# Graph attention layer with layer norm and routed mixture-of-experts feed-forward network

A Trainium2 kernel in raw Bass, and a series of changes to it. Each change is traced through the code, then its result is given.

The kernel first runs ten chunks of five 125-node blocks through the four slots of `tr`. The sync queue loads `x`, the vector and scalar queues normalise the rows, the tensor queue turns them and forms dot products, and the sync queue stores finished rows to `table`. Meanwhile weights are staged in `w_staged`, two experts per batch, and split into `HI` and `LO` parts. Afterwards 25 groups of two blocks load edges, gather `table` rows into `rows`, form the attention result and run eight experts over three layers in a software-pipelined timetable. Every order between queues comes from an explicit semaphore count; within the vector queue `v.drain()` separates dependent steps.

## The inputs

The reference program's inputs, by name, type and shape:

~~~text
x: float32 [6250, 256]
src: int32 [100000]
dst: int32 [100000]
edge_attr_64: float32 [100000, 64]
L0_gnn_W: float32 [256, 256]
L0_gnn_A: float32 [1, 576]
L0_ffn_Wr: float32 [256, 8]
L0_ffn_br: float32 [8]
L0_ffn_W1: float32 [8, 256, 256]
L0_ffn_b1: float32 [8, 256]
L0_ffn_g1: float32 [8, 256]
L0_ffn_be1: float32 [8, 256]
L0_ffn_m1: float32 [8, 256]
L0_ffn_v1: float32 [8, 256]
L0_ffn_W2: float32 [8, 256, 256]
L0_ffn_b2: float32 [8, 256]
L0_ffn_g2: float32 [8, 256]
L0_ffn_be2: float32 [8, 256]
L0_ffn_m2: float32 [8, 256]
L0_ffn_v2: float32 [8, 256]
L0_ffn_Wo: float32 [8, 256, 256]
L0_ffn_bo: float32 [8, 256]
~~~

## The kernel

This version passes the check below. Parts that the changes do not touch are left out, as marked.

~~~python
from contextlib import ExitStack
import concourse.bass as bass
from concourse import mybir
F32 = mybir.dt.float32
F32R = mybir.dt.float32r
BF16 = mybir.dt.bfloat16
I32 = mybir.dt.int32
U32 = mybir.dt.uint32
ALU = mybir.AluOpType
ACT = mybir.ActivationFunctionType
AX = mybir.AxisListType
NODES, EDGES, F, EDIM, EXPERTS = 6250, 100000, 256, 64, 8
NB = 125
NB_HALF = (NB + 1) // 2
BLOCKS = NODES // NB
GROUPS = BLOCKS // 2
TILES = 17
CAP = TILES * 128
ROW = F + 2
KC = F // 128
SPAN = 32
ROWS_D = EDGES // SPAN
PS = 125
CB = 5
CHUNKS = BLOCKS // CB
CHUNK_BUFS = 4
EVEN_BLOCKS, ODD_BLOCKS = range(0, CB, 2), range(1, CB, 2)
ALPHA, LN_EPS, BN_EPS = 0.2, 1e-5, 1e-3
FAR = 1e30
HI, LO = 0, 1
STAGED = 6
PRODUCTS = ((HI, HI), (HI, LO), (LO, HI))
NT_ROUNDS = [(0, 6), (6, 12), (12, 17)]
SLOTS = 24
FRAMES = 3
BLOCK_STEPS = {
# ... lines 37 to 40 left out
GROUP_STEPS = {
# ... lines 42 to 44 left out
AGG_PARTS = [(0, 6), (6, 12), (12, 17)]
FIRST_LAYER = {1: 32, 2: 36, 3: 40}
def timetable():
    steps, layers = {}, {}
    for name, slot in BLOCK_STEPS.items():
        for q in range(2):
            steps.setdefault(slot + q * (SLOTS // 2), []).append((name, q))
    for name, slot in GROUP_STEPS.items():
        steps.setdefault(slot, []).append((name, 0))
    for layer, slot in FIRST_LAYER.items():
        for e in range(EXPERTS):
            layers[slot + 3 * e] = (layer, e)
    return steps, layers
STEPS, LAYERS = timetable()
def gnn_ffn_program(nc, x, src, dst, edge_attr, gnn_W, gnn_A, Wr, br, W1, b1, g1, be1, m1, v1,
                    W2, b2, g2, be2, m2, v2, Wo, bo, out):
    table = nc.dram_tensor("table", (NODES, ROW), F32, kind="Internal").ap()
# ... lines 62 to 64 left out
    with ExitStack() as ctx:
        def sb(name, shape, dt=F32):
            return ctx.enter_context(nc.sbuf_tensor(name, shape, dt))
        def sem(name):
            return ctx.enter_context(nc.semaphore(name))
        def pair(name):
            return [sem(f"{name}{q}") for q in range(2)]
        def bank(name, dt=F32):
            return ctx.enter_context(nc.psum_tensor(name, [128, 2048 // (2 if dt == BF16 else 4)], dt))
# ... lines 74 to 115 left out
        TR = CHUNK_BUFS * CB * ROW
# ... lines 117 to 157 left out
        R = EXPERTS * KC
# ... lines 159 to 163 left out
        SAMPLES = EDGES // PS // SPAN
        HALF = BLOCKS * SAMPLES // 2
        below = masked_mem[0:PS, 0:HALF].bitcast(BF16).rearrange("p (b n) -> p b n", b=BLOCKS)
        window = masked_mem[0:BLOCKS, HALF:HALF + SPAN].bitcast(I32)
        in_row = masked_mem[0:BLOCKS, HALF + SPAN:HALF + 2 * SPAN]
        dst_all = mine_T.rearrange("p j e -> p (j e)")[0:PS, 0:2 * EDGES // PS].bitcast(I32)
        p_agg = bank("p_agg")
        p_nt = [bank("p_nt0", BF16), bank("p_nt1", BF16)]
        p_att = bank("p_att")
        p_mix = bank("p_mix")
        p_l1 = bank("p_l1")
        p_l2 = bank("p_l2")
        p_l3 = bank("p_l3")
        p_dots = [p_l1, p_l2]
        l_gnn = sem("l_gnn")
        l_dst = sem("l_dst")
        l_bn = sem("l_bn")
        l_small = sem("l_small")
        l_w = sem("l_w")
        w_hi_ready = sem("w_hi_ready")
        w_split = sem("w_split")
        l_x = [sem(f"l_x{k}") for k in range(CHUNK_BUFS)]
        consts_ready = sem("consts_ready")
        gwT_done = sem("gwT_done")
        u_copied = sem("u_copied")
        u_done = sem("u_done")
        gw_copied = sem("gw_copied")
        counts_ready = sem("counts_ready")
        counts_summed = sem("counts_summed")
        row_ready = sem("row_ready")
        window_loaded = sem("window_loaded")
        start_ready = sem("start_ready")
# ... lines 196 to 201 left out
        stats_ready = sem("stats_ready")
        std_ready = sem("std_ready")
        rstd_ready = sem("rstd_ready")
        table_rows = sem("table_rows")
        h_turned = sem("h_turned")
        hT_ready = pair("hT_ready")
        dotted = sem("dotted")
        dots_read = sem("dots_read")
        row_complete = sem("row_complete")
        table_stored = pair("table_stored")
        edges_loaded = pair("edges_loaded")
        x_loaded = pair("x_loaded")
        products_ready = pair("products_ready")
        gathered = pair("gathered")
        other_ready = pair("other_ready")
        nt_done = sem("nt_done")
        mine_ready = sem("mine_ready")
        half_ready = sem("half_ready")
        colmax_ready = sem("colmax_ready")
# ... lines 221 to 252 left out
        h2_full = sem("h2_full")
        h2_hi_ready = sem("h2_hi_ready")
        h2_ready = sem("h2_ready")
        l3_done = sem("l3_done")
        y_added = sem("y_added")
        out_stored = sem("out_stored")
        def wait(eng, semaphore, value):
            if not isinstance(value, int) or value > 0:
                eng.wait_ge(semaphore, value)
        def over_groups(eng, attention, experts, behind=0):
            def frame(i, ages):
                for s in range(SLOTS):
                    for age in ages:
                        if s + age * SLOTS - behind in LAYERS:
                            experts(i - age, *LAYERS[s + age * SLOTS - behind])
                    for age in ages:
                        for what, q in STEPS.get(s + age * SLOTS, []):
                            attention(i - age, what, q)
            frame(0, (0,))
            frame(1, (1, 0))
            with eng.Fori(FRAMES - 1, GROUPS) as i:
                frame(i, (2, 1, 0))
            frame(GROUPS, (2, 1))
            frame(GROUPS + 1, (2,))
        block = ctx.enter_context(nc.Block())
        @block.sync
        def _(sp):
            sp.dma_start(gw, gnn_W.rearrange("(c p) f -> p c f", p=128)).then_inc(l_gnn, 16)
            sp.dma_start(a_cols[:], gnn_A[0, 0:2 * F].rearrange("(c p) -> p c", p=128), allow_slow_non_contiguous=True).then_inc(l_gnn, 16)
            sp.dma_start(a_e[:], gnn_A[0:1, 2 * F:2 * F + EDIM].broadcast_to([128, EDIM])).then_inc(l_gnn, 16)
            def load_chunk(c):
                sp.dma_start(tr[:, c % CHUNK_BUFS, :, 0:F], x_blocks[:, c * CB:(c + 1) * CB, :]).then_inc(l_x[c % CHUNK_BUFS], 16)
            load_chunk(0)
            sp.dma_start(dst_all, dst.rearrange("(p n) -> p n", p=PS)).then_inc(l_dst, 16)
            load_chunk(1)
            load_chunk(2)
            for n, a in enumerate((b1, g1, be1, m1, v1, b2, g2, be2, m2, v2)):
                sp.dma_start(bn_in[:, n, :], a.rearrange("e (c p) -> (e c) p", p=128)).then_inc(l_bn, 16)
            sp.dma_start(wr[:], Wr.rearrange("(c p) e -> p c e", p=128)).then_inc(l_small, 16)
            sp.dma_start(br_row[:], br.rearrange("(o e) -> o e", o=1)).then_inc(l_small, 16)
            sp.dma_start(bo_sb[:], bo).then_inc(l_small, 16)
            sp.wait_ge(consts_ready, 1)
            load_chunk(3)
            for c in range(CHUNKS):
                if c < EXPERTS // 2:
                    wait(sp, w_split, c * STAGED)
                    for n in range(STAGED):
                        w, k = (W1, W2, Wo)[n % 3], n // 3
                        sp.dma_start(w_staged[:, n], w[c * 2 + k].rearrange("(c p) f -> p c f", p=128)).then_inc(l_w, 16)
                sp.wait_ge(row_complete, c + 1)
                sp.dma_start(table_blocks[:, c * CB:(c + 1) * CB, :], tr[:, c % CHUNK_BUFS]).then_inc(table_stored[c % 2], 16)
                if CHUNK_BUFS <= c + 3 < CHUNKS:
                    sp.wait_ge(table_stored[(c - 1) % 2], (c + 1) // 2 * 16)
                    load_chunk(c + 3)
            sp.wait_ge(starts_ready, 1)
            def load_edges(i, q):
                first = sp.value_load(starts[0:1, bass.ds(i * 2 + q, 1)], min_val=0, max_val=EDGES - CAP)
                for t, of in ((src_t, src), (dst_t, dst)):
                    sp.dma_start(t[:, q, :], of[bass.ds(first, CAP)].rearrange("(p j) -> p j", j=TILES)).then_inc(edges_loaded[q], 16)
                sp.dma_start(attr[:, q], edge_attr[bass.ds(first, CAP), :].rearrange("(p j) d -> p j d", j=TILES)).then_inc(edges_loaded[q], 16)
            def load_x(i, q):
                sp.dma_start(x1[:, q, :], x[bass.ds(i * (2 * NB) + q * NB, NB), :]).then_inc(x_loaded[q], 16)
            def store_out(g):
                sp.wait_ge(y_added, g * EXPERTS + EXPERTS + 1)
                sp.dma_start(out[bass.ds(g * (2 * NB), 2 * NB), :].rearrange("(q p) f -> p q f", p=NB), acc[:]).then_inc(out_stored, 16)
            def next_edges(i):
                for q in range(2):
                    sp.wait_ge(gathered[q], i * (16 * TILES))
                    sp.wait_ge(other_ready[q], i)
                    load_edges(i, q)
            def next_x(i):
                sp.wait_ge(base_ready, i)
                for q in range(2):
                    load_x(i, q)
# ... lines 327 to 337 left out
            for g in range(GROUPS - 3, GROUPS):
                store_out(g)
            sp.wait_ge(out_stored, 16 * (GROUPS + 1))
        @block.gpsimd
        def _(pool):
            nc.gpsimd.memset(ones[:], 1.0)
            nc.gpsimd.memset(ident[:], 0.0)
            nc.gpsimd.memset(eps_ln[:], LN_EPS)
            nc.gpsimd.memset(eps_bn[:], BN_EPS)
            nc.gpsimd.memset(two_blocks[:], float(2 * NB))
            for q in range(2):
                nc.gpsimd.memset(block_base[:, q:q + 1], float(NB * q - 2 * NB))
            nc.gpsimd.iota(bound_row_i[:], pattern=[[NB, BLOCKS]], base=0, channel_multiplier=0)
            nc.gpsimd.iota(bound_col_i[:], pattern=[[0, 1]], base=0, channel_multiplier=NB)
            nc.gpsimd.iota(ids_i, pattern=[[1, NB], [0, TILES]], base=0, channel_multiplier=0)
            pool.drain()
            nc.gpsimd.affine_select(out=ident[:], in_=ident[:], compare_op=ALU.not_equal, fill=1.0, base=0,
                                    pattern=[[-1, 128]], channel_multiplier=1)
            nc.gpsimd.tensor_copy(bound_row[:], bound_row_i[:])
            nc.gpsimd.tensor_copy(bound_col[:], bound_col_i[:])
            nc.gpsimd.tensor_copy(node_ids.rearrange("p n j -> p (n j)"), ids_i)
            pool.drain()
            nc.gpsimd.tensor_copy(ident_b[:], ident[:]).then_inc(consts_ready, 1)
            def split_weights(i):
                for n in range(STAGED):
                    pool.wait_ge(l_w, i * (16 * STAGED) + 16 * STAGED)
                    w, k = (w1, w2, wo)[n % 3], n // 3
                    e = bass.ds(i * (2 * KC) + k * KC, KC)
                    nc.gpsimd.tensor_copy(w[:, HI, e], w_staged[:, n]).then_inc(w_hi_ready, 1)
                    pool.wait_ge(w_hi_ready, i * STAGED + n + 1)
                    nc.gpsimd.tensor_tensor(w[:, LO, e], w_staged[:, n], w[:, HI, e].bitcast(F32), ALU.subtract).then_inc(w_split, 1)
            pool.wait_ge(row_ready, 1)
            nc.gpsimd.indirect_dma_start(window, None, dst_rows, bass.IndirectOffsetOnAxis(ap=row_i[:].bitcast(U32), axis=0)).then_inc(window_loaded, 16)
            with pool.Fori(0, EXPERTS // 2) as i:
                split_weights(i)
            pool.wait_ge(w_split, 3 * EXPERTS)
            for parity in range(2):
                pool.wait_ge(table_stored[parity], 16 * (CHUNKS // 2))
            def gather(i, q):
                wait(pool, other_ready[q], i)
                pool.wait_ge(edges_loaded[q], i * 48 + 48)
                nc.gpsimd.tensor_tensor(block_base[:, q:q + 1], block_base[:, q:q + 1], two_blocks[:], ALU.add)
                wait(pool, agg_done, i * 2 + q - 1)
                nc.gpsimd.tensor_tensor(attr[:, q], attr[:, q], a_e[:].unsqueeze(1).broadcast_to([128, TILES, EDIM]),
                                        ALU.mult).then_inc(products_ready[q], 1)
                for j in range(TILES):
                    nc.gpsimd.indirect_dma_start(
                        rows[:, q, j, :], None, table,
                        bass.IndirectOffsetOnAxis(ap=src_t[:, q, j:j + 1].bitcast(U32), axis=0)).then_inc(gathered[q], 16)
            for q in range(2):
                gather(0, q)
            with pool.Fori(1, GROUPS) as i:
                for q in range(2):
                    gather(i, q)
        @block.scalar
        def _(act):
            act.nop().then_inc(h1_ready, 1)
            act.nop().then_inc(h2_ready, 1)
            act.nop().then_inc(out_stored, 16)
            act.nop().then_inc(hT_ready[1], 1)
            act.wait_ge(consts_ready, 1)
            act.wait_ge(l_bn, 160)
            for l in range(2):
                last = nc.scalar.activation(bn_tmp[:, l, :], bn_in[:, 5 * l + 4, :], ACT.Sqrt, bias=eps_bn[0:EXPERTS * KC, :])
            last.then_inc(bn_var_ready, 1)
            def deviations(c, k):
                act.wait_ge(stats_ready, c + 1)
                nc.scalar.activation(std[:, k % 2, :], mv[:, k % 2, :, 1], ACT.Sqrt, bias=eps_ln[0:NB, :]).then_inc(std_ready, 1)
            def normalise_rows(c, k):
                act.wait_ge(rstd_ready, c + 1)
                for b in range(CB):
                    nc.scalar.activation(tr[:, k, b, 0:F], tr[:, k, b, 0:F], ACT.Identity,
                                         bias=nmr[:, k % 2, b:b + 1], scale=rstd[:, k % 2, b:b + 1]).then_inc(table_rows, 1)
            def copy_turned_rows(c):
                for n, b in enumerate(ODD_BLOCKS):
                    act.wait_ge(h_turned, c * CB + b + 1)
                    act.wait_ge(dotted, c * CB + max(b - 1, 0) + 1)
                    nc.scalar.activation(hT[:, 1], p_agg[:, 0:KC * NB], ACT.Copy).then_inc(hT_ready[1], 1)
            def over_chunks(c, k):
                if not isinstance(c, int) or c + 1 < CHUNKS:
                    normalise_rows(c + 1, (k + 1) % CHUNK_BUFS)
                copy_turned_rows(c)
                if not isinstance(c, int) or c + 2 < CHUNKS:
                    deviations(c + 2, (k + 2) % CHUNK_BUFS)
            deviations(0, 0)
            normalise_rows(0, 0)
            deviations(1, 1)
            with act.Fori(0, CHUNKS // CHUNK_BUFS) as i:
                for k in range(CHUNK_BUFS):
                    over_chunks(i * CHUNK_BUFS + k, k)
            for c in range(CHUNKS // CHUNK_BUFS * CHUNK_BUFS, CHUNKS):
                over_chunks(c, c % CHUNK_BUFS)
            def attention(i, what, q):
                b = i * 2 + q
                if what in ("nt0", "nt1", "nt2"):
                    r = int(what[2])
                    lo, hi = NT_ROUNDS[r]
                    act.wait_ge(nt_done, b * 3 + r + 1)
                    if r == 0:
                        wait(act, spread_done, b)
                    nc.scalar.activation(mine_T[:, lo:hi, :].rearrange("p j e -> p (j e)"),
                                         p_nt[(r) % 2][0:NB, 0:(hi - lo) * 128], ACT.Copy, bias=1.0, scale=-1.0).then_inc(mine_ready, 1)
                elif what == "exp":
                    act.wait_ge(score_ready, b + 1)
                    wait(act, wgt_ready, b)
                    nc.scalar.activation(ex[:], score[:], ACT.Exp).then_inc(exp_ready, 1)
                elif what == "scale":
                    act.wait_ge(den_ready, b + 1)
                    wait(act, agg_turned, b)
                    nc.scalar.activation(agg, p_agg[0:NB, 0:F], ACT.Copy, scale=den[:, 1:2]).then_inc(agg_ready, 1)
                elif what == "turned":
                    act.wait_ge(agg_turned, b + 1)
                    nc.scalar.activation(aggT.rearrange("p c n -> p (c n)"), p_mix[:, 0:KC * NB], ACT.Copy).then_inc(aggT_ready, 1)
                elif what == "std":
                    act.wait_ge(moments_ready, i + 1)
                    nc.scalar.activation(lnstd[:], lnmv[:, :, 1], ACT.Sqrt, bias=eps_ln[0:NB, :]).then_inc(lnstd_ready, 1)
                elif what == "x_hi":
                    act.wait_ge(x_turned, i + 1)
                    nc.scalar.activation(xT[:, HI].rearrange("p c n -> p (c n)"), p_mix[:, 0:KC * 2 * NB], ACT.Copy).then_inc(xT_hi_ready, 1)
                elif what == "route_exp":
                    act.wait_ge(negmax_ready, i + 1)
                    for z in range(2):
                        last = nc.scalar.activation(r_exp[:, z, :], p_mix[0:NB, z * EXPERTS:(z + 1) * EXPERTS], ACT.Exp,
                                                    bias=r_negmax[:, z:z + 1], accum_out=r_sum[:, z:z + 1])
                    last.then_inc(r_exp_ready, 1)
                elif what == "turned_w":
                    act.wait_ge(w_turned, i + 1)
                    nc.scalar.activation(r_wT, p_mix[0:EXPERTS, 0:2 * NB], ACT.Copy).then_inc(wT_ready, 1)
            def experts(g, layer, e):
                n = g * EXPERTS + e
                if layer == 3:
                    return
                done, bank_, h, full, hi_ready, lo_ready = ((l1_done, p_l1, h1, h1_full, h1_hi_ready, h1_ready),
                                                            (l2_done, p_l2, h2, h2_full, h2_hi_ready, h2_ready))[layer - 1]
                act.wait_ge(lo_ready, n + 1)
                act.wait_ge(done, n + 1)
                for m in range(KC):
                    k = e * KC + m
                    last = nc.scalar.activation(h_full[:, layer - 1, m, :], bank_[:, m * 2 * NB:(m + 1) * 2 * NB], ACT.Relu,
                                                bias=bn_cols[:, 2 * layer - 1, k:k + 1], scale=bn_cols[:, 2 * layer - 2, k:k + 1])
                last.then_inc(full, 1)
                act.wait_ge(full, n + 1)
                nc.scalar.activation(h[:, e % 2, HI], h_full[:, layer - 1], ACT.Copy).then_inc(hi_ready, 1)
            act.wait_ge(bn_cols_ready, 1)
            over_groups(act, attention, experts)
        @block.vector
        def _(v):
            V = nc.vector
            v.nop().then_inc(y_added, 1)
            V.memset(tr[:, :, :, F:F + 1], 1.0)
            v.nop().then_inc(hT_ready[0], 1)
            def stats(c, k):
                v.wait_ge(l_x[k], (c - k) * (16 // CHUNK_BUFS) + 16)
                for b in range(CB):
                    V.bn_stats(st6[:, k % 2, b, :], tr[:, k, b, 0:F])
                v.drain()
                for b in range(CB):
                    last = V.bn_aggr(mv[:, k % 2, b, :], st6[:, k % 2, b, :])
                last.then_inc(stats_ready, 1)
            def scale(c, k):
                v.wait_ge(std_ready, c + 1)
                V.reciprocal(rstd[:, k % 2, :], std[:, k % 2, :])
                v.drain()
                V.scalar_tensor_tensor(out=nmr[:, k % 2, :], in0=mv[:, k % 2, :, 0], scalar=-1.0, in1=rstd[:, k % 2, :],
                                       op0=ALU.mult, op1=ALU.mult).then_inc(rstd_ready, 1)
            def copy_turned_rows(c):
                for b in EVEN_BLOCKS:
                    v.wait_ge(h_turned, c * CB + b + 1)
                    v.wait_ge(dotted, c * CB + max(b - 1, 0) + 1)
                    V.tensor_copy(hT[:, 0], p_mix[:, 0:KC * NB]).then_inc(hT_ready[0], 1)
            def complete_rows(c, k):
                v.wait_ge(dotted, c * CB + CB + 1)
                dots = p_dots[k % 2][0:NB, 0:2 * CB].rearrange("p (b s) -> p b s", s=2)
                V.tensor_copy(tr[:, k, :, F + 1], dots[:, :, 0]).then_inc(row_complete, 1)
                V.tensor_copy(sdst[:, bass.ds(c * CB, CB)], dots[:, :, 1]).then_inc(dots_read, 1)
            def over_chunks(c, k):
                more = not isinstance(c, int) or c + 2 < CHUNKS
                if more:
                    stats(c + 2, (k + 2) % CHUNK_BUFS)
                copy_turned_rows(c)
                complete_rows(c, k)
                if more:
                    scale(c + 2, (k + 2) % CHUNK_BUFS)
            stats(0, 0)
            v.wait_ge(l_dst, 16)
            v.wait_ge(consts_ready, 1)
            V.tensor_tensor(below, dst_all.rearrange("p (n s) -> p n s", s=SPAN)[:, :, 0].unsqueeze(1).broadcast_to([PS, BLOCKS, SAMPLES]),
                            bound_row[0:PS, :].unsqueeze(2).broadcast_to([PS, BLOCKS, SAMPLES]), ALU.is_lt)
            v.drain()
            V.tensor_reduce(below_n[:], below, AX.X, ALU.add).then_inc(counts_ready, 1)
# ... lines 528 to 531 left out
            v.wait_ge(counts_summed, 1)
            V.tensor_scalar(row_f[:], p_att[0:BLOCKS, 0:1], -1.0, 0.0, ALU.add, ALU.max)
            v.drain()
            V.tensor_copy(row_i[:], row_f[:]).then_inc(row_ready, 1)
# ... lines 536 to 559 left out
            v.wait_ge(bn_turned, 1)
            V.tensor_copy(bn_cols.rearrange("p n k -> p (n k)"), p_l3[:, 0:4 * EXPERTS * KC]).then_inc(bn_cols_ready, 1)
            with v.Fori(0, CHUNKS // CHUNK_BUFS) as i:
                for k in range(CHUNK_BUFS):
# ... lines 564 to 576 left out
            def greatest(q, lo, hi):
                V.scalar_tensor_tensor(out=masked[:, 0:hi - lo], in0=other[:, q, lo:hi], scalar=-FAR,
                                       in1=t_edge[:, q, :].unsqueeze(1).broadcast_to([128, hi - lo, TILES]), op0=ALU.mult, op1=ALU.add)
                v.drain()
                return V.tensor_reduce(colmax[:, lo:hi], masked[:, 0:hi - lo], AX.X, ALU.max)
            def attention(i, what, q):
                b = i * 2 + q
                if what == "edges":
# ... lines 585 to 587 left out
                    v.drain()
                    wait(v, nt_done, (b - 1) * 3)
                    V.tensor_tensor(other[:, q], dst_l[:].unsqueeze(1).broadcast_to([128, NB, TILES]), node_ids[:],
                                    ALU.not_equal).then_inc(other_ready[q], 1)
# ... lines 592 to 600 left out
                elif what == "nodemax":
# ... lines 602 to 615 left out
                    v.drain()
                    V.tensor_tensor(node6[:, 5:6], node_t[:, 3:4], node6[:, 4:5], ALU.subtract).then_inc(node_ready, 1)
                elif what == "score":
                    v.wait_ge(spread_done, b + 1)
# ... lines 620 to 629 left out
                elif what == "weights":
                    v.wait_ge(exp_ready, b + 1)
                    wait(v, agg_turned, b)
                    V.scalar_tensor_tensor(out=wgt[:], in0=other[:, q].rearrange("p n j -> p j n"), scalar=0.0,
                                           in1=ex[:].unsqueeze(2).broadcast_to([128, TILES, NB]),
# ... lines 635 to 640 left out
                elif what == "residual":
                    v.wait_ge(projected, b + 1)
                    v.wait_ge(x_loaded[q], i * 16 + 16)
                    V.tensor_tensor(x1[:, q, :], p_mix[0:NB, F:2 * F], x1[:, q, :], ALU.add).then_inc(x1_ready, 1)
                elif what == "moments":
                    v.drain()
# ... lines 647 to 652 left out
                elif what == "normalise":
                    v.wait_ge(lnstd_ready, i + 1)
                    wait(v, x_turned, i)
                    V.reciprocal(lnr[:], lnstd[:])
                    v.drain()
# ... lines 658 to 660 left out
                elif what == "x_lo":
                    v.wait_ge(xT_hi_ready, i + 1)
                    V.tensor_tensor(xT[:, LO].rearrange("p c n -> p (c n)"), p_mix[:, 0:KC * 2 * NB],
                                    xT[:, HI].rearrange("p c n -> p (c n)").bitcast(F32), ALU.subtract).then_inc(xT_ready, 1)
                elif what == "route_max":
                    v.wait_ge(routed, i + 1)
# ... lines 667 to 675 left out
                elif what == "base":
                    v.wait_ge(bias_done, i + 1)
                    V.tensor_tensor(base[:], p_mix[0:NB, :].rearrange("p (q f) -> p q f", q=2), x1[:], ALU.add).then_inc(base_ready, 1)
            def experts(g, layer, e):
                n = g * EXPERTS + e
                if layer < 3:
                    h, hi_ready, ready = ((h1, h1_hi_ready, h1_ready), (h2, h2_hi_ready, h2_ready))[layer - 1]
                    v.wait_ge(hi_ready, n + 1)
                    V.tensor_tensor(h[:, e % 2, LO], h_full[:, layer - 1], h[:, e % 2, HI].bitcast(F32), ALU.subtract).then_inc(ready, 1)
                    return
                if e == 0:
                    v.wait_ge(out_stored, g * 16 + 16)
                    V.tensor_copy(gate[:], r_w[:])
                    v.drain()
                v.wait_ge(l3_done, n + 1)
                for z in range(2):
                    last = V.scalar_tensor_tensor(out=acc[:, z, :], in0=p_l3[0:NB, z * F:(z + 1) * F], scalar=gate[:, z, e:e + 1],
                                                  in1=(base if e == 0 else acc)[:, z, :], op0=ALU.mult, op1=ALU.add)
                last.then_inc(y_added, 1)
            over_groups(v, attention, experts, behind=1)
        @block.tensor
        def _(pe):
            T = nc.tensor
            pe.wait_ge(consts_ready, 1)
            pe.wait_ge(l_gnn, 48)
            for k in range(KC):
                for c in range(KC):
                    o = (k * KC + c) * 128
                    last = T.transpose(p_l1[:, o:o + 128], gw[:, c, k * 128:(k + 1) * 128], ident[:])
# ... lines 705 to 711 left out
            pe.wait_ge(counts_ready, 1)
            T.matmul(p_att[0:BLOCKS, 0:1], below_n[:], ones[0:PS, 0:1], start=True, stop=True).then_inc(counts_summed, 1)
            pe.wait_ge(start_ready, 1)
            T.matmul(p_att[0:1, 64:64 + BLOCKS], start_col[:], ident[0:BLOCKS, 0:BLOCKS], start=True, stop=True).then_inc(start_turned, 1)
# ... lines 716 to 723 left out
            pe.wait_ge(l_small, 48)
            pe.nop().then_inc(dotted, 1)
            pe.nop().then_inc(dots_read, 2)
            def over_chunks(c, k):
                def turn_row(b):
                    pe.wait_ge(table_rows, c * CB + b + 1)
                    pe.wait_ge(hT_ready[b % 2], c * len((EVEN_BLOCKS, ODD_BLOCKS)[b % 2]) + b // 2 + 1)
                    for f in range(KC):
                        last = T.transpose((p_mix, p_agg)[b % 2][:, f * NB:(f + 1) * NB], tr[:, k, b, f * 128:(f + 1) * 128], ident[0:NB, 0:NB])
                    last.then_inc(h_turned, 1)
                def dot_row(b):
                    pe.wait_ge(hT_ready[b % 2], c * len((EVEN_BLOCKS, ODD_BLOCKS)[b % 2]) + b // 2 + 2)
                    if b == 0:
                        pe.wait_ge(dots_read, c + 1)
                    for f in range(KC):
                        last = T.matmul(p_dots[k % 2][0:NB, 2 * b:2 * b + 2], hT[:, b % 2, f * NB:(f + 1) * NB], u_cols[:, f, :],
                                        start=(f == 0), stop=(f == KC - 1))
                    last.then_inc(dotted, 1)
                turn_row(0)
                for b in range(1, CB):
                    turn_row(b)
                    dot_row(b - 1)
                dot_row(CB - 1)
# ... lines 747 to 751 left out
            def attention(i, what, q):
                b = i * 2 + q
                if what in ("nt0", "nt1", "nt2"):
                    r = int(what[2])
                    lo, hi = NT_ROUNDS[r]
                    if r == 0:
                        pe.wait_ge(other_ready[q], i + 1)
                        wait(pe, mine_ready, b * 3)
                    if r == 2:
                        pe.wait_ge(mine_ready, b * 3 + 1)
# ... lines 762 to 764 left out
                elif what == "colmax":
                    pe.wait_ge(colmax_ready, b + 1)
                    wait(pe, score_ready, b)
                    T.transpose(p_att[0:NB, 0:128], colmax[:], ident[:]).then_inc(colmax_turned, 1)
                elif what == "spread":
# ... lines 770 to 781 left out
                elif what == "turn":
                    pe.wait_ge(agg_ready, b + 1)
                    if q == 0:
                        wait(pe, base_ready, i)
                    else:
                        pe.wait_ge(x1_ready, b)
# ... lines 788 to 803 left out
                elif what == "route":
                    pe.wait_ge(xT_ready, i + 1)
                    for z in range(2):
                        o = p_mix[0:NB, z * EXPERTS:(z + 1) * EXPERTS]
                        for c in range(KC):
                            for part in (HI, LO):
                                T.matmul(o, xT[:, part, c, z * NB:(z + 1) * NB].bitcast(F32), wr[:, c, :],
                                         start=(c == 0 and part == HI), stop=False)
                        last = T.matmul(o, ones[0:1, 0:NB], br_row[:], start=False, stop=True)
                    last.then_inc(routed, 1)
                elif what == "turn_w":
                    pe.wait_ge(r_w_ready, i + 1)
                    for z in range(2):
                        last = T.transpose(p_mix[0:EXPERTS, z * NB:(z + 1) * NB], r_w[:, z, :], ident[0:NB, 0:NB])
                    last.then_inc(w_turned, 1)
                elif what == "bias":
                    pe.wait_ge(wT_ready, i + 1)
                    for z in range(2):
                        last = T.matmul(p_mix[0:NB, z * F:(z + 1) * F], r_wT[:, z * NB:(z + 1) * NB], bo_sb[:], start=True, stop=True)
                    last.then_inc(bias_done, 1)
            def experts(g, layer, e):
                n = g * EXPERTS + e
                if layer == 1:
                    if e == 0:
                        pe.wait_ge(xT_ready, g + 1)
                        pe.wait_ge(w_split, 3 * EXPERTS)
                    pe.wait_ge(h1_ready, n + 1)
                    for m in range(KC):
                        for c in range(KC):
                            for a, b in PRODUCTS:
                                last = T.matmul(p_l1[:, m * 2 * NB:(m + 1) * 2 * NB], w1[:, a, e * KC + c, m * 128:(m + 1) * 128], xT[:, b, c, :],
                                                start=(c == 0 and (a, b) == PRODUCTS[0]), stop=(c == KC - 1 and (a, b) == PRODUCTS[-1]))
                    last.then_inc(l1_done, 1)
                elif layer == 2:
                    pe.wait_ge(h2_ready, n + 1)
                    pe.wait_ge(h1_ready, n + 2)
                    for m in range(KC):
                        for c in range(KC):
                            for a, b in PRODUCTS:
                                last = T.matmul(p_l2[:, m * 2 * NB:(m + 1) * 2 * NB], w2[:, a, e * KC + c, m * 128:(m + 1) * 128], h1[:, e % 2, b, c, :],
                                                start=(c == 0 and (a, b) == PRODUCTS[0]), stop=(c == KC - 1 and (a, b) == PRODUCTS[-1]))
                    last.then_inc(l2_done, 1)
                else:
# ... lines 847 to 855 left out
_INS = ['x', 'src', 'dst', 'edge_attr_64', 'L0_gnn_W', 'L0_gnn_A', 'L0_ffn_Wr', 'L0_ffn_br', 'L0_ffn_W1', 'L0_ffn_b1',
        'L0_ffn_g1', 'L0_ffn_be1', 'L0_ffn_m1', 'L0_ffn_v1', 'L0_ffn_W2', 'L0_ffn_b2', 'L0_ffn_g2', 'L0_ffn_be2',
        'L0_ffn_m2', 'L0_ffn_v2', 'L0_ffn_Wo', 'L0_ffn_bo']
def kernel(**inputs):
# ... lines 860 to 864 left out
    for name in _INS:
        a = _np.ascontiguousarray(inputs[name])
        arrays[f"in_{name}_dram"] = a
        args.append(nc.dram_tensor(f"in_{name}_dram", a.shape, mybir.dt.from_np(a.dtype), kind="ExternalInput").ap())
    out = nc.dram_tensor("out_dram", (NODES, F), F32, kind="ExternalOutput").ap()
# ... lines 870 to 873 left out
~~~

## The check

Each version is built for the chip and then run in the instruction-level simulator with its race detector on. The run must end, and the outputs must be finite and agree with the reference within bounds. A version can fail by a data race (a PSUM bank conflict among them), a semaphore race, a deadlock, NaN or inf, wrong values, a read of memory that it has not written, or a refusal by the build. The simulator fills memory that was never written with NaN and refuses most reads of bytes that still belong to an earlier tile.

## Change 1, to the kernel above

~~~diff
--- before.py
+++ after.py
@@ -283,27 +283,27 @@
             def load_chunk(c):
                 sp.dma_start(tr[:, c % CHUNK_BUFS, :, 0:F], x_blocks[:, c * CB:(c + 1) * CB, :]).then_inc(l_x[c % CHUNK_BUFS], 16)
             load_chunk(0)
-            sp.dma_start(dst_all, dst.rearrange("(p n) -> p n", p=PS)).then_inc(l_dst, 16)
             load_chunk(1)
             load_chunk(2)
+            load_chunk(3)
+            sp.dma_start(dst_all, dst.rearrange("(p n) -> p n", p=PS)).then_inc(l_dst, 16)
             for n, a in enumerate((b1, g1, be1, m1, v1, b2, g2, be2, m2, v2)):
                 sp.dma_start(bn_in[:, n, :], a.rearrange("e (c p) -> (e c) p", p=128)).then_inc(l_bn, 16)
             sp.dma_start(wr[:], Wr.rearrange("(c p) e -> p c e", p=128)).then_inc(l_small, 16)
             sp.dma_start(br_row[:], br.rearrange("(o e) -> o e", o=1)).then_inc(l_small, 16)
             sp.dma_start(bo_sb[:], bo).then_inc(l_small, 16)
             sp.wait_ge(consts_ready, 1)
-            load_chunk(3)
             for c in range(CHUNKS):
-                if c < EXPERTS // 2:
-                    wait(sp, w_split, c * STAGED)
-                    for n in range(STAGED):
-                        w, k = (W1, W2, Wo)[n % 3], n // 3
-                        sp.dma_start(w_staged[:, n], w[c * 2 + k].rearrange("(c p) f -> p c f", p=128)).then_inc(l_w, 16)
-                sp.wait_ge(row_complete, c + 1)
-                sp.dma_start(table_blocks[:, c * CB:(c + 1) * CB, :], tr[:, c % CHUNK_BUFS]).then_inc(table_stored[c % 2], 16)
                 if CHUNK_BUFS <= c + 3 < CHUNKS:
                     sp.wait_ge(table_stored[(c - 1) % 2], (c + 1) // 2 * 16)
                     load_chunk(c + 3)
+                if c % 3 == 0:
+                    wait(sp, w_split, c // 3 * STAGED)
+                    for n in range(STAGED):
+                        w, k = (W1, W2, Wo)[n % 3], n // 3
+                        sp.dma_start(w_staged[:, n], w[c // 3 * 2 + k].rearrange("(c p) f -> p c f", p=128)).then_inc(l_w, 16)
+                sp.wait_ge(row_complete, c + 1)
+                sp.dma_start(table_blocks[:, c * CB:(c + 1) * CB, :], tr[:, c % CHUNK_BUFS]).then_inc(table_stored[c % 2], 16)
             sp.wait_ge(starts_ready, 1)
             def load_edges(i, q):
                 first = sp.value_load(starts[0:1, bass.ds(i * 2 + q, 1)], min_val=0, max_val=EDGES - CAP)
~~~

The change issues `load_chunk(3)` before the wait on `consts_ready`, moves the `dst_all` load after it, and in the chunk loop refills first and stages weights every third chunk. Two things are to be checked: whether the bytes of slot 3 of `tr` are free before `consts_ready` is raised, and whether the `table_stored` wait covers the store of the slot that `load_chunk(c + 3)` refills.

`consts_ready` is raised by the gpsimd queue's last setup copy, so the wait orders a load only against that setup. Targets such as `ident` and `node_ids` are read again once `tr` is in use, so they lie elsewhere; `bound_row_i[:]` and `bound_col_i[:]` are small whole tensors. The scratch `ids_i` covers 125 × 17 = 2125 consecutive words. Such a run reaching slot 3's 258-word rows would contain a column `F`, and `V.memset(tr[:, :, :, F:F + 1], 1.0)` already writes those columns with no wait in the passing kernel. Slot 3 is free.

`load_chunk(c + 3)` runs for c = 1 to 6 and refills the slot of chunk c - 1. Stores 0 to c - 1 are then issued, (c + 1) // 2 of them on `table_stored[(c - 1) % 2]`, so the wait asks for every increment issued there: 16 at c = 1, 48 at c = 6.

Staging at c = 0, 3, 6, 9 waits for 0, 6, 12, 18 on `w_split`, each time for every batch staged so far. Those splits need `l_w` and `row_ready`, the latter raised by the vector queue before its chunk loop.

Verdict: it passes the check.

Result: the version passed the check.

## Change 2, to the kernel above

~~~diff
--- before.py
+++ after.py
@@ -208,7 +208,7 @@
         dotted = sem("dotted")
         dots_read = sem("dots_read")
         row_complete = sem("row_complete")
-        table_stored = pair("table_stored")
+        table_stored = sem("table_stored")
         edges_loaded = pair("edges_loaded")
         x_loaded = pair("x_loaded")
         products_ready = pair("products_ready")
@@ -300,9 +300,9 @@
                         w, k = (W1, W2, Wo)[n % 3], n // 3
                         sp.dma_start(w_staged[:, n], w[c * 2 + k].rearrange("(c p) f -> p c f", p=128)).then_inc(l_w, 16)
                 sp.wait_ge(row_complete, c + 1)
-                sp.dma_start(table_blocks[:, c * CB:(c + 1) * CB, :], tr[:, c % CHUNK_BUFS]).then_inc(table_stored[c % 2], 16)
+                sp.dma_start(table_blocks[:, c * CB:(c + 1) * CB, :], tr[:, c % CHUNK_BUFS]).then_inc(table_stored, 16)
                 if CHUNK_BUFS <= c + 3 < CHUNKS:
-                    sp.wait_ge(table_stored[(c - 1) % 2], (c + 1) // 2 * 16)
+                    sp.wait_ge(table_stored, 16 * c)
                     load_chunk(c + 3)
             sp.wait_ge(starts_ready, 1)
             def load_edges(i, q):
@@ -371,8 +371,7 @@
             with pool.Fori(0, EXPERTS // 2) as i:
                 split_weights(i)
             pool.wait_ge(w_split, 3 * EXPERTS)
-            for parity in range(2):
-                pool.wait_ge(table_stored[parity], 16 * (CHUNKS // 2))
+            pool.wait_ge(table_stored, 16 * CHUNKS)
             def gather(i, q):
                 wait(pool, other_ready[q], i)
                 pool.wait_ge(edges_loaded[q], i * 48 + 48)
~~~

The change replaces the two `table_stored` semaphores, chosen by chunk parity, with one semaphore that every table store increments. Two things are to be checked: whether `table_stored` at `16 * c` means that the store of chunk `c - 1` has finished when `load_chunk(c + 3)` is issued, and whether `16 * CHUNKS` covers every store to `table` before the first gather.

Each pass c of the sync queue's chunk loop issues the store of chunk c, adding 16 to `table_stored`, and for c = 1 to 6 only then reaches `sp.wait_ge(table_stored, 16 * c)`. So c + 1 stores have been issued when the wait asks for c of them. The wait first runs at c = 1: stores 0 and 1 are out, 32 increments are on their way, and the value awaited is 16. Nothing between the two stores waits for store 0, because `w_split` comes from the gpsimd queue's splits and `row_complete` from the vector queue.

The DMA page of the Trainium skill says that completion is not FIFO per issuing engine, and that two DMAs in flight on one semaphore can fill each other's count. Increments of store 1 can therefore meet the 16 while store 0 still reads slot 0 of `tr`. `load_chunk(4)` would then be issued with rows of store 0 still on their way to `table`, on a chip too.

At the second place ten stores add 160 in all, and `16 * CHUNKS` is 160, so that wait needs every store and holds. The wait at c = 1 cannot tell which store met it.

Verdict: it fails with a semaphore race.

Result: the version failed with a semaphore race.

~~~text
SemaphoreRace: SP (I-92) waits for semaphore $137 table_stored >= 16, which can be met by SP (I-81) (incremented it to 16) and also by SP (I-90) (incremented it to 32): on hardware the wait may pass after either.
~~~

## Change 3, on top of change 1

This one passes the check and is taken as given; some later changes start from it.

~~~diff
--- before.py
+++ after.py
@@ -182,6 +182,8 @@
         l_w = sem("l_w")
         w_hi_ready = sem("w_hi_ready")
         w_split = sem("w_split")
+        last_hi_ready = sem("last_hi_ready")
+        last_split = sem("last_split")
         l_x = [sem(f"l_x{k}") for k in range(CHUNK_BUFS)]
         consts_ready = sem("consts_ready")
         gwT_done = sem("gwT_done")
@@ -259,6 +261,9 @@
         def wait(eng, semaphore, value):
             if not isinstance(value, int) or value > 0:
                 eng.wait_ge(semaphore, value)
+        def last_weights(n):
+            k = (EXPERTS - 2 + n // 3) * KC
+            return (w1, w2, wo)[n % 3][:, :, k:k + KC]
         def over_groups(eng, attention, experts, behind=0):
             def frame(i, ages):
                 for s in range(SLOTS):
@@ -283,16 +288,16 @@
             def load_chunk(c):
                 sp.dma_start(tr[:, c % CHUNK_BUFS, :, 0:F], x_blocks[:, c * CB:(c + 1) * CB, :]).then_inc(l_x[c % CHUNK_BUFS], 16)
             load_chunk(0)
+            sp.dma_start(dst_all, dst.rearrange("(p n) -> p n", p=PS)).then_inc(l_dst, 16)
             load_chunk(1)
             load_chunk(2)
-            load_chunk(3)
-            sp.dma_start(dst_all, dst.rearrange("(p n) -> p n", p=PS)).then_inc(l_dst, 16)
             for n, a in enumerate((b1, g1, be1, m1, v1, b2, g2, be2, m2, v2)):
                 sp.dma_start(bn_in[:, n, :], a.rearrange("e (c p) -> (e c) p", p=128)).then_inc(l_bn, 16)
             sp.dma_start(wr[:], Wr.rearrange("(c p) e -> p c e", p=128)).then_inc(l_small, 16)
             sp.dma_start(br_row[:], br.rearrange("(o e) -> o e", o=1)).then_inc(l_small, 16)
             sp.dma_start(bo_sb[:], bo).then_inc(l_small, 16)
             sp.wait_ge(consts_ready, 1)
+            load_chunk(3)
             for c in range(CHUNKS):
                 if CHUNK_BUFS <= c + 3 < CHUNKS:
                     sp.wait_ge(table_stored[(c - 1) % 2], (c + 1) // 2 * 16)
@@ -368,9 +373,8 @@
                     nc.gpsimd.tensor_tensor(w[:, LO, e], w_staged[:, n], w[:, HI, e].bitcast(F32), ALU.subtract).then_inc(w_split, 1)
             pool.wait_ge(row_ready, 1)
             nc.gpsimd.indirect_dma_start(window, None, dst_rows, bass.IndirectOffsetOnAxis(ap=row_i[:].bitcast(U32), axis=0)).then_inc(window_loaded, 16)
-            with pool.Fori(0, EXPERTS // 2) as i:
+            with pool.Fori(0, EXPERTS // 2 - 1) as i:
                 split_weights(i)
-            pool.wait_ge(w_split, 3 * EXPERTS)
             for parity in range(2):
                 pool.wait_ge(table_stored[parity], 16 * (CHUNKS // 2))
             def gather(i, q):
@@ -384,8 +388,9 @@
                     nc.gpsimd.indirect_dma_start(
                         rows[:, q, j, :], None, table,
                         bass.IndirectOffsetOnAxis(ap=src_t[:, q, j:j + 1].bitcast(U32), axis=0)).then_inc(gathered[q], 16)
-            for q in range(2):
-                gather(0, q)
+            gather(0, 0)
+            pool.wait_ge(last_split, STAGED)
+            gather(0, 1)
             with pool.Fori(1, GROUPS) as i:
                 for q in range(2):
                     gather(i, q)
@@ -403,24 +408,24 @@
             def deviations(c, k):
                 act.wait_ge(stats_ready, c + 1)
                 nc.scalar.activation(std[:, k % 2, :], mv[:, k % 2, :, 1], ACT.Sqrt, bias=eps_ln[0:NB, :]).then_inc(std_ready, 1)
-            def normalise_rows(c, k):
-                act.wait_ge(rstd_ready, c + 1)
-                for b in range(CB):
+            def normalise_rows(c, k, blocks):
+                for b in blocks:
                     nc.scalar.activation(tr[:, k, b, 0:F], tr[:, k, b, 0:F], ACT.Identity,
                                          bias=nmr[:, k % 2, b:b + 1], scale=rstd[:, k % 2, b:b + 1]).then_inc(table_rows, 1)
-            def copy_turned_rows(c):
+            def over_chunks(c, k):
                 for n, b in enumerate(ODD_BLOCKS):
                     act.wait_ge(h_turned, c * CB + b + 1)
                     act.wait_ge(dotted, c * CB + max(b - 1, 0) + 1)
                     nc.scalar.activation(hT[:, 1], p_agg[:, 0:KC * NB], ACT.Copy).then_inc(hT_ready[1], 1)
-            def over_chunks(c, k):
-                if not isinstance(c, int) or c + 1 < CHUNKS:
-                    normalise_rows(c + 1, (k + 1) % CHUNK_BUFS)
-                copy_turned_rows(c)
+                    if not isinstance(c, int) or c + 1 < CHUNKS:
+                        if n == 0:
+                            act.wait_ge(rstd_ready, c + 2)
+                        normalise_rows(c + 1, (k + 1) % CHUNK_BUFS, (range(0, 3), range(3, CB))[n])
                 if not isinstance(c, int) or c + 2 < CHUNKS:
                     deviations(c + 2, (k + 2) % CHUNK_BUFS)
             deviations(0, 0)
-            normalise_rows(0, 0)
+            act.wait_ge(rstd_ready, 1)
+            normalise_rows(0, 0, range(CB))
             deviations(1, 1)
             with act.Fori(0, CHUNKS // CHUNK_BUFS) as i:
                 for k in range(CHUNK_BUFS):
@@ -478,6 +483,9 @@
                 last.then_inc(full, 1)
                 act.wait_ge(full, n + 1)
                 nc.scalar.activation(h[:, e % 2, HI], h_full[:, layer - 1], ACT.Copy).then_inc(hi_ready, 1)
+            act.wait_ge(l_w, 16 * 3 * EXPERTS)
+            for n in range(STAGED):
+                nc.scalar.activation(last_weights(n)[:, HI], w_staged[:, n], ACT.Copy).then_inc(last_hi_ready, 1)
             act.wait_ge(bn_cols_ready, 1)
             over_groups(act, attention, experts)
         @block.vector
@@ -692,6 +700,10 @@
                     last = V.scalar_tensor_tensor(out=acc[:, z, :], in0=p_l3[0:NB, z * F:(z + 1) * F], scalar=gate[:, z, e:e + 1],
                                                   in1=(base if e == 0 else acc)[:, z, :], op0=ALU.mult, op1=ALU.add)
                 last.then_inc(y_added, 1)
+            for n in range(STAGED):
+                v.wait_ge(last_hi_ready, n + 1)
+                w = last_weights(n)
+                V.tensor_tensor(w[:, LO], w_staged[:, n], w[:, HI].bitcast(F32), ALU.subtract).then_inc(last_split, 1)
             over_groups(v, attention, experts, behind=1)
         @block.tensor
         def _(pe):
@@ -826,7 +838,8 @@
                 if layer == 1:
                     if e == 0:
                         pe.wait_ge(xT_ready, g + 1)
-                        pe.wait_ge(w_split, 3 * EXPERTS)
+                        pe.wait_ge(w_split, 3 * EXPERTS - STAGED)
+                        pe.wait_ge(last_split, STAGED)
                     pe.wait_ge(h1_ready, n + 1)
                     for m in range(KC):
                         for c in range(KC):
~~~

## Change 4, to the kernel above

~~~diff
--- before.py
+++ after.py
@@ -500,11 +500,6 @@
                 v.drain()
                 V.scalar_tensor_tensor(out=nmr[:, k % 2, :], in0=mv[:, k % 2, :, 0], scalar=-1.0, in1=rstd[:, k % 2, :],
                                        op0=ALU.mult, op1=ALU.mult).then_inc(rstd_ready, 1)
-            def copy_turned_rows(c):
-                for b in EVEN_BLOCKS:
-                    v.wait_ge(h_turned, c * CB + b + 1)
-                    v.wait_ge(dotted, c * CB + max(b - 1, 0) + 1)
-                    V.tensor_copy(hT[:, 0], p_mix[:, 0:KC * NB]).then_inc(hT_ready[0], 1)
             def complete_rows(c, k):
                 v.wait_ge(dotted, c * CB + CB + 1)
                 dots = p_dots[k % 2][0:NB, 0:2 * CB].rearrange("p (b s) -> p b s", s=2)
@@ -512,9 +507,12 @@
                 V.tensor_copy(sdst[:, bass.ds(c * CB, CB)], dots[:, :, 1]).then_inc(dots_read, 1)
             def over_chunks(c, k):
                 more = not isinstance(c, int) or c + 2 < CHUNKS
-                if more:
-                    stats(c + 2, (k + 2) % CHUNK_BUFS)
-                copy_turned_rows(c)
+                for b in EVEN_BLOCKS:
+                    v.wait_ge(h_turned, c * CB + b + 1)
+                    v.wait_ge(dotted, c * CB + max(b - 1, 0) + 1)
+                    V.tensor_copy(hT[:, 0], p_mix[:, 0:KC * NB]).then_inc(hT_ready[0], 1)
+                    if b == 0 and more:
+                        stats(c + 2, (k + 2) % CHUNK_BUFS)
                 complete_rows(c, k)
                 if more:
                     scale(c + 2, (k + 2) % CHUNK_BUFS)
~~~

The change folds the vector queue's `copy_turned_rows` into `over_chunks` and runs `stats` for chunk `c + 2` after the copy of block 0 instead of before all copies. Two things are to be checked: whether the waits on `l_x`, `h_turned`, `dotted` and `stats_ready` in the new order form no cycle, and whether `mv` and `st6` are free when `stats` rewrites them.

The block 0 copy waits for `h_turned` and `dotted` at 5c + 1. The first needs chunk c normalised, which the scalar queue does a pass earlier; the second was already awaited by `complete_rows(c - 1)`, or comes from the opening `nop`. `stats(c + 2)` then needs `l_x`: a chunk from 4 on is loaded in sync pass c - 1, behind `row_complete` at c and `w_split` for batches staged in earlier passes. Of the steps of pass c, the block 2 copy needs only block 0's copy and tensor work. Block 4 also needs the scalar copy of block 1, behind `rstd_ready` at c + 2 from the previous vector pass. The scalar wait on `stats_ready` at c + 3 follows its copies, and in vector pass c only `scale(c + 2)` depends on it. No circle closes.

`stats(c + 2)` rewrites half c % 2 of `mv` and `st6`, last filled for chunk c. `h_turned` at 5c + 1 implies `table_rows` at 5c + 1, then `rstd_ready` and `std_ready` at c + 1. So `scale(c)` and `deviations(c)` have read `mv`, and `bn_aggr`, whose result they used, has read `st6`.

Verdict: it passes the check.

Result: the version passed the check.

## Change 5, on top of change 3

~~~diff
--- before.py
+++ after.py
@@ -508,11 +508,6 @@
                 v.drain()
                 V.scalar_tensor_tensor(out=nmr[:, k % 2, :], in0=mv[:, k % 2, :, 0], scalar=-1.0, in1=rstd[:, k % 2, :],
                                        op0=ALU.mult, op1=ALU.mult).then_inc(rstd_ready, 1)
-            def copy_turned_rows(c):
-                for b in EVEN_BLOCKS:
-                    v.wait_ge(h_turned, c * CB + b + 1)
-                    v.wait_ge(dotted, c * CB + max(b - 1, 0) + 1)
-                    V.tensor_copy(hT[:, 0], p_mix[:, 0:KC * NB]).then_inc(hT_ready[0], 1)
             def complete_rows(c, k):
                 v.wait_ge(dotted, c * CB + CB + 1)
                 dots = p_dots[k % 2][0:NB, 0:2 * CB].rearrange("p (b s) -> p b s", s=2)
@@ -520,9 +515,12 @@
                 V.tensor_copy(sdst[:, bass.ds(c * CB, CB)], dots[:, :, 1]).then_inc(dots_read, 1)
             def over_chunks(c, k):
                 more = not isinstance(c, int) or c + 2 < CHUNKS
-                if more:
-                    stats(c + 2, (k + 2) % CHUNK_BUFS)
-                copy_turned_rows(c)
+                for b in EVEN_BLOCKS:
+                    v.wait_ge(h_turned, c * CB + b + 1)
+                    v.wait_ge(dotted, c * CB + max(b - 1, 0) + 1)
+                    V.tensor_copy(hT[:, 0], p_mix[:, 0:KC * NB]).then_inc(hT_ready[0], 1)
+                    if b == 0 and more:
+                        stats(c + 2, (k + 2) % CHUNK_BUFS)
                 complete_rows(c, k)
                 if more:
                     scale(c + 2, (k + 2) % CHUNK_BUFS)
~~~

The change moves the vector queue's `stats` for chunk `c + 2` between its copies of block 0 and block 2, and folds `copy_turned_rows` into `over_chunks`. Two things are to be checked: whether `stats` rewrites its half of `mv` only after `deviations` has read it, and whether the new order forms no cycle with the scalar queue's waits on `h_turned`, `rstd_ready` and `stats_ready`.

`stats(c + 2)` writes `mv[:, k % 2]`, the half last filled for chunk c and read by `deviations(c)` and `scale(c)`. In front of it now stands the block 0 copy with `h_turned` at 5c + 1. `turn_row(0)` raises that only after `table_rows` reaches 5c + 1, and the scalar queue normalises chunk c only after `rstd_ready` is c + 1. `scale(c)` raises `rstd_ready` after `std_ready` is c + 1, which `deviations(c)` raises when it completes. Both reads are done.

In scalar pass c the block 1 copy needs `turn_row(1)`, whose rows were normalised in pass c - 1. `rstd_ready` at c + 2 comes from `scale(c + 1)`, at the end of vector pass c - 1. The block 3 copy needs `turn_row(3)` and `dot_row(1)`, which ask for `hT_ready[1]` at 2c + 2 and follow `dot_row(0)` and `turn_row(2)`, which ask for `hT_ready[0]` at 3c + 2: the copies of blocks 1 and 0.

So the scalar queue reaches `deviations(c + 2)` without the block 2 copy, and `stats(c + 2)` itself waits only for `l_x`, loaded behind the store of chunk c - 2. Every wait points backwards.

Verdict: it passes the check.

Result: the version passed the check.

## Change 6, on top of change 3

~~~diff
--- before.py
+++ after.py
@@ -373,8 +373,9 @@
                     nc.gpsimd.tensor_tensor(w[:, LO, e], w_staged[:, n], w[:, HI, e].bitcast(F32), ALU.subtract).then_inc(w_split, 1)
             pool.wait_ge(row_ready, 1)
             nc.gpsimd.indirect_dma_start(window, None, dst_rows, bass.IndirectOffsetOnAxis(ap=row_i[:].bitcast(U32), axis=0)).then_inc(window_loaded, 16)
-            with pool.Fori(0, EXPERTS // 2 - 1) as i:
+            with pool.Fori(0, EXPERTS // 2) as i:
                 split_weights(i)
+            pool.wait_ge(w_split, 3 * EXPERTS)
             for parity in range(2):
                 pool.wait_ge(table_stored[parity], 16 * (CHUNKS // 2))
             def gather(i, q):
@@ -388,9 +389,8 @@
                     nc.gpsimd.indirect_dma_start(
                         rows[:, q, j, :], None, table,
                         bass.IndirectOffsetOnAxis(ap=src_t[:, q, j:j + 1].bitcast(U32), axis=0)).then_inc(gathered[q], 16)
-            gather(0, 0)
-            pool.wait_ge(last_split, STAGED)
-            gather(0, 1)
+            for q in range(2):
+                gather(0, q)
             with pool.Fori(1, GROUPS) as i:
                 for q in range(2):
                     gather(i, q)
@@ -508,11 +508,6 @@
                 v.drain()
                 V.scalar_tensor_tensor(out=nmr[:, k % 2, :], in0=mv[:, k % 2, :, 0], scalar=-1.0, in1=rstd[:, k % 2, :],
                                        op0=ALU.mult, op1=ALU.mult).then_inc(rstd_ready, 1)
-            def copy_turned_rows(c):
-                for b in EVEN_BLOCKS:
-                    v.wait_ge(h_turned, c * CB + b + 1)
-                    v.wait_ge(dotted, c * CB + max(b - 1, 0) + 1)
-                    V.tensor_copy(hT[:, 0], p_mix[:, 0:KC * NB]).then_inc(hT_ready[0], 1)
             def complete_rows(c, k):
                 v.wait_ge(dotted, c * CB + CB + 1)
                 dots = p_dots[k % 2][0:NB, 0:2 * CB].rearrange("p (b s) -> p b s", s=2)
@@ -520,9 +515,12 @@
                 V.tensor_copy(sdst[:, bass.ds(c * CB, CB)], dots[:, :, 1]).then_inc(dots_read, 1)
             def over_chunks(c, k):
                 more = not isinstance(c, int) or c + 2 < CHUNKS
-                if more:
-                    stats(c + 2, (k + 2) % CHUNK_BUFS)
-                copy_turned_rows(c)
+                for b in EVEN_BLOCKS:
+                    v.wait_ge(h_turned, c * CB + b + 1)
+                    v.wait_ge(dotted, c * CB + max(b - 1, 0) + 1)
+                    V.tensor_copy(hT[:, 0], p_mix[:, 0:KC * NB]).then_inc(hT_ready[0], 1)
+                    if b == 0 and more:
+                        stats(c + 2, (k + 2) % CHUNK_BUFS)
                 complete_rows(c, k)
                 if more:
                     scale(c + 2, (k + 2) % CHUNK_BUFS)
~~~

The change makes the gpsimd queue split all weight batches again, drops its wait on `last_split` before `gather(0, 1)`, and moves the vector queue's `stats` after the block 0 copy. Two things are to be checked: whether all writes to the slices that `last_weights` returns are ordered, and whether every read of `w_staged` has finished before the bytes it occupies are reused.

`last_weights(n)` starts at `k = (EXPERTS - 2 + n // 3) * KC`, which is 12 for n = 0 to 2 and 14 for n = 3 to 5. The scalar queue waits for `l_w` at 16 × 3 × 8 = 384, then copies `w_staged[:, n]` into `last_weights(n)[:, HI]`. With `pool.Fori(0, EXPERTS // 2)` the gpsimd queue also runs i = 3: it waits for `l_w` at 3 × 96 + 96 = 384 and copies the same staged weights into `w[:, HI, e]`, with `e` starting at 12 and then 14. Both queues open on the same count and neither waits for the other. At n = 0 the `HI` slice of `w1` at 12 has two unordered writers; the `LO` slices have two as well, gpsimd and vector.

The second place is also open. The dropped `pool.wait_ge(last_split, STAGED)` was the only thing holding `gather(0, 1)` behind the scalar and vector reads of `w_staged`; `w_split` counts gpsimd work alone. The gathers follow `split_weights(3)` on the same queue, so the double write to `w1` is met first. The moved `stats` only runs later on its queue.

Verdict: it fails with a data race.

Result: the version failed with a data race.

~~~text
RaceCondition: Single-core race (core 0)
WRITE(w1) without proper synchronization with prior op WRITE(w1) which is Activation instruction #83, but this WRITE is only synchronized with Activation instructions through #78.
Prior Instruction I-869 : ACT Activation wait:S[l_w]>=384 out=[dt.float32r@w1_set+3072:[[8192, 128], [1, 512]]] in=[dt.float32@rows_set+5160:[[8772, 128], [1, 512]], 0, 1, 0] func=ActivationFunctionType.Copy  update:S[last_hi_ready]++1
Current Instruction I-392 :  PL TensorCopy out=[dt.float32r@w1_set:R[Pool_tmp_399][[8192, 128], [1, 512]]] in=[dt.float32@rows_set+5160:[[8772, 128], [1, 512]]]  update:S[w_hi_ready]++1
~~~
